# A change to a kernel

A Trainium2 kernel in raw Bass. Each change is traced through the code before it is run; then its result is given, and at the end why.

## The inputs

From the reference program:

~~~python
kernel_name = 'mk_gnn_preln_d2_gnn_r32_62fa8a'
~~~

The reference program's inputs, by name, type and shape:

~~~text
x: float32 [1250, 128]
src: int32 [20000]
dst: int32 [20000]
edge_attr_4: float32 [20000, 4]
L0_gnn_W: float32 [128, 128]
L0_gnn_b_W: float32 [128]
L0_gnn_a_src: float32 [128]
L0_gnn_a_dst: float32 [128]
L0_gnn_a_b: float32 [1]
L0_gnn_res_W: float32 [128, 128]
L0_gnn_res_b: float32 [128]
L0_gnn_Wi: float32 [384, 128]
L0_gnn_Wh_g: float32 [384, 128]
L0_gnn_bi: float32 [384]
L0_gnn_bh: float32 [384]
L1_gnn_W_edge: float32 [4, 128, 128]
L1_gnn_b_edge: float32 [4, 128]
L1_gnn_W_ih: float32 [384, 128]
L1_gnn_W_hh: float32 [384, 128]
L1_gnn_b_ih: float32 [384]
L1_gnn_b_hh: float32 [384]
~~~

## The kernel

This version passes the check below. Parts that the changes do not touch are left out, as marked.

~~~python
# ... lines 1 to 5 stand in the diff
ALU = mybir.AluOpType
ACT = mybir.ActivationFunctionType
AX = mybir.AxisListType
F32 = mybir.dt.float32
F16 = mybir.dt.float16
BF16 = mybir.dt.bfloat16
F8 = mybir.dt.float8e4
I32 = mybir.dt.int32
U16 = mybir.dt.uint16
P = 128
# ... lines 16 to 19 left out
NT = -(-N // P)
NP = NT * P
LAST = N - (NT - 1) * P
ET = -(-E // P)
EFULL = E // P
# ... lines 25 to 30 stand in the diff
SUB = WIN // 2
NW = NP // WIN
NS = NP // SUB
ETP = -(-ET // GROUP) * GROUP
assert ETP % LANE_PART == 0 and ETP % SLOW == 0
SLOTS = NW * ETP
KIND_0 = 31
CELLS = NT * WIN
HALF = CELLS // 2
# ... lines 40 to 45 left out
CHUNKS = ((0, 256), (256, 256), (512, 192), (704, 192), (896, 192), (1088, N - 1088))
NC1 = len(CHUNKS)
NG = NC1 // 2
RARE = 4
NSLOT = 26
SLOT_0 = ET - NSLOT
RARE_SPANS = ((0, 16), (13, NSLOT))
# ... lines 53 to 67 left out
B_W, A_SRC, A_DST, B_RES, B_GI, B_GH, B_IH, B_HH, B_EDGE, NB = 0, 1, 2, 3, 4, 7, 10, 13, 16, 20
def build(nc, x, src, dst, attr, W, b_W, a_src, a_dst, a_b, res_W, res_b, Wi, Wh_g, bi, bh,
          W_edge, b_edge, W_ih, W_hh, b_ih, b_hh, out):
    with ExitStack() as ctx:
        def sb(name, shape, dt):
            return ctx.enter_context(nc.sbuf_tensor(name, shape, dt))
# ... lines 74 to 77 left out
        def sems(tag, names):
            return namedtuple("Semaphores", names)(*(sem(tag + n) for n in names.split()))
        ident = sb("ident", [P, P], F32)
        diff = sb("diff", [P, P], F32)
        ones = sb("ones", [P, P], F32)
        iota = sb("iota", [P, CELLS], F16)
# ... lines 84 to 88 left out
        zero16 = sb("zero16", [P, HALF], BF16)
        power = sb("power", [P, NT], F32)
        few = sb("few", [P, 1], F32)
        ident16 = sb("ident16", [P, P], F16)
        a_rows = sb("a_rows", [P, P], F32)
        far = sb("far", [P, 1], F32)
        store = sb("store", [P, ETP * P], BF16)
        used = [0]
        def carve(shape, dt, size):
            lo, n = used[0], size * int(np.prod(shape))
            used[0] += n
            assert used[0] <= 2 * ETP * P
            v = store[:, lo // 2:(lo + n) // 2]
# ... lines 102 to 107 left out
        tmp_i = carve([4, 2, P], I32, 4)
        src_r = carve([2, P], I32, 4)
        dst_r = carve([2, P], I32, 4)
# ... lines 111 to 115 left out
        lane_hot = carve([P, ETP], BF16, 2)
        used[0] = 0
        m16 = [carve([NT, TYPES, 2, P], F16, 2) for q in range(2)]
        win_lo = sb("win_lo", [P, 2], F32)
        win_hi = sb("win_hi", [P, 2], F32)
        below = sb("below", [P, 2, NS], F32)
# ... lines 122 to 133 stand in the diff
        packed = digit_words[:, 0]
        full = digit_words[:].rearrange("p a n -> p (a n)")[:, 0:4 * TYPES * P].bitcast(F32).rearrange(
            "p (u n) -> p u n", u=2)
        tallies = sb("tallies", [P, 5 * NT * P], BF16)
        count = tallies[:, 0:2 * NT * P].bitcast(F32)
        excess = tallies[:, 2 * NT * P:3 * NT * P]
# ... lines 140 to 153 left out
        absent, s_rows, exp_a, exp_b = (scores[:, q] for q in range(4))
# ... lines 155 to 161 left out
        lane_no = exp_b[:, 0:P * LANE_PART // 2].bitcast(F16).rearrange("p (l k) -> p l k", l=P)
# ... lines 163 to 185 left out
        attn = sb("attn", [P, NT, P], F32)
# ... lines 187 to 208 left out
        by_type = spare[:, at:at + 2 * (TYPES + 1) * ETP].bitcast(F32)
        total = sb("total", [P, 2], F32)
# ... lines 211 to 215 left out
        slot_f = w_gat[:, 0:2 * NSLOT].rearrange("p (a u) -> p a u", a=2)
        slot_row = w_gat[:, 2 * NSLOT:3 * NSLOT].bitcast(I32)
        slot_dst = w_gat[:, 3 * NSLOT:3 * NSLOT + NHOT]
        slot_i = [b[:, q * NSLOT:(q + 1) * NSLOT].bitcast(I32) for b, n in ((diff, 4), (b_cols, 3)) for q in range(n)]
        slot_hot = tallies[:, 0:NHOT * RARE_W].bitcast(F16).rearrange("p (u d) -> p u d", u=NHOT)
# ... lines 221 to 227 stand in the diff
        big = ps("big", [P, 4, 512])
        small = ps("small", [P, 4, 512])
        psA, psB, psC, psD = (small[:, q] for q in range(4))
# ... lines 231 to 242 stand in the diff
        X = sems("x_", "ps sum stats mv var rstd norm hn hT_ps hT")
        F = sems("f_", "ps out")
        M = sems("m_", "rows index hots even odd near far")
        V = sems("v_", "total total_ps verdict general")
        Z = sems("z_", "plain flat lift bent start weights cells slot pair window counts sums kept biased zero nodes nodes_sb taken")
        table_rows = [nc.dram_tensor(f"messages_{q}", (TYPES * NP, 2 * P), F16) for q in range(2)]
        block = ctx.enter_context(nc.Block())
        def fwin(f):
            return f.rearrange("p (i d) -> p i d", i=NT)
        def there(n):
# ... lines 253 to 267 stand in the diff
            return (n * 2 + half) * ETP + k * SLOW + u
        def cell_banks(layer, k):
            pair = k % 2 if layer == 1 else (0, 0, 1, 0, 1)[k]
            return ((big[:, 2], big[:, 3]), (psB, psC))[pair]
# ... lines 272 to 278 left out
        def gather_bank(s, c):
            lo = start(1, c) - start(1, c // 2 * 2)
            return (psD, psA)[(NG * s + c // 2) % 2][:, lo:lo + width(1, c)]
        def nodes_bank(c):
            return big[:, c, 0:CH] if c < 2 else psA[:, 0:CH]
        @block.sync
        def _(sp):
            rest = EFULL - P
            sp.wait_ge(C.pads, 4)
# ... lines 288 to 302 left out
            def message_rows(s):
                for i in range(NT):
                    sp.wait_ge(T.lo, NT * s + i + 1)
# ... lines 306 to 324 left out
        def _(pool):
            g = nc.gpsimd
            g.memset(dst_r, PAD_DST).then_inc(C.pads, 1)
            g.memset(src_r[:, 1], 0).then_inc(C.pads, 1)
            g.memset(attr_r[:, 1], 0.0).then_inc(C.pads, 1)
            g.memset(xn[:, NT - 1], 0.0).then_inc(C.pads, 1)
            kw = dict(allow_small_or_imprecise_dtypes=True)
            g.iota(diff[:], pattern=[[1, P]], base=0, channel_multiplier=-1, **kw).then_inc(C.iota, 1)
            g.iota(iota_w[:], pattern=[[1, NS]], base=0, channel_multiplier=0, **kw).then_inc(C.iota, 1)
            g.iota(base_w[:], pattern=[[CELLS, NW]], base=0, channel_multiplier=0, **kw).then_inc(C.iota, 1)
            g.iota(row_up[:], pattern=[[P, 2]], base=1, channel_multiplier=1, **kw).then_inc(C.iota, 1)
            g.iota(row_down[:], pattern=[[-P, 2]], base=2 * P, channel_multiplier=-1, **kw).then_inc(C.iota, 1)
            g.iota(iota[:], pattern=[[1, CELLS]], base=0, channel_multiplier=0, **kw).then_inc(C.iota, 1)
            g.memset(zero16[:], 0.0).then_inc(C.const, 1)
            g.memset(power[:], -0.5).then_inc(C.const, 1)
# ... lines 340 to 345 stand in the diff
            pool.wait_ge(C.const, 5)
            norm_scale()
            pool.wait_ge(S0.bias_sb, 1)
            pool.wait_ge(E1.sq, 1)
# ... lines 350 to 353 left out
            g.tensor_tensor(edge_sq[:], edge_sq[:], edge_b[:], ALU.add).then_inc(E1.link, 1)
            pool.wait_ge(E1.link, 2)
            g.tensor_tensor(edge_q[:, 0:2], edge_sq[:, 0:2], edge_sq[:, 2:4], ALU.add).then_inc(E1.link, 1)
            pool.wait_ge(E1.link, 3)
            g.tensor_tensor(edge_q[:, 2:3], edge_q[:, 0:1], edge_q[:, 1:2], ALU.add).then_inc(E1.link, 1)
            pool.wait_ge(E1.link, 4)
            g.tensor_scalar(edge_q[:, 2:3], edge_q[:, 2:3], 1e-30, None, ALU.add).then_inc(E1.link, 1)
# ... lines 361 to 363 left out
            g.tensor_tensor(edge_b[:], be, edge_up[:, 0:1].to_broadcast([P, TYPES]), ALU.mult).then_inc(E1.bias, 1)
# ... lines 365 to 368 left out
            def slow_cells(n, J):
                pool.wait_ge(Z.window, 2 * n + 1)
# ... lines 371 to 401 left out
        def _(act):
            a = nc.scalar
            a.dma_start(wn[:, W_GAT], W).then_inc(L.w0, 16)
            a.dma_start(brow[B_W:B_W + 1], b_W.rearrange("(a d) -> a d", a=1)).then_inc(L.bias, 16)
            a.dma_start(brow[A_SRC:A_SRC + 1], a_src.rearrange("(a d) -> a d", a=1)).then_inc(L.bias, 16)
            a.dma_start(brow[A_DST:A_DST + 1], a_dst.rearrange("(a d) -> a d", a=1)).then_inc(L.bias, 16)
            a.dma_start(brow[B_RES:B_RES + 1], res_b.rearrange("(a d) -> a d", a=1)).then_inc(L.bias, 16)
            for v, at in ((bi, B_GI), (bh, B_GH), (b_ih, B_IH), (b_hh, B_HH)):
                a.dma_start(brow[at:at + 3], v.rearrange("(a d) -> a d", d=P)).then_inc(L.bias, 16)
            a.dma_start(ab_col[:], a_b.rearrange("(a b) -> a b", a=1).to_broadcast([P, 1])).then_inc(L.ab, 16)
            a.dma_start(wn[:, W_RES], res_W).then_inc(L.w1, 16)
            a.dma_start(brow[B_EDGE:B_EDGE + TYPES], b_edge).then_inc(L.bias, 16)
            for v, at, s in ((Wi, W_GI, L.w2), (Wh_g, W_GH, L.w3)):
                a.dma_start(wn[:, at:at + 3], v.rearrange("(g o) d -> o g d", o=P)).then_inc(s, 16)
            act.wait_ge(C.iota, 6)
            a.copy(lane_no, iota[:, 0:P].unsqueeze(2).to_broadcast([P, P, LANE_PART])).then_inc(C.lane_no, 1)
            act.wait_ge(S0.lanes_T, 1)
            a.copy(lanes16[:], big[:, 3, 0:ETP]).then_inc(S0.lanes16, 1)
            a.copy(fields[:, 0], big[:, 3, 0:ETP])
            act.wait_ge(S0.fields_T, 1)
            a.copy(fields[:, 2], psD[:, 0:ETP]).then_inc(S0.fields, 1)
            a.copy(fields[:, 1], psC[:, 0:ETP]).then_inc(S0.fields, 1)
            def layernorm_relu(tiles):
                for i in tiles:
                    last = a.activation(hn[:, i], xn[:, i], ACT.Relu, bias=nmr[:, i:i + 1],
# ... lines 427 to 441 stand in the diff
                    act.wait_ge(K.probs, n)
                a.activation(count[:], smallf[:, 0:NP], ACT.Copy, accum_out=total).then_inc(K.counted, 1)
            def excesses(n):
                act.wait_ge(K.counted, n + 1)
                if n > 0:
                    act.wait_ge(K.excess, n)
                a.activation(excess[:], count[:], ACT.Relu, bias=few[:, 0:1],
                             accum_out=excess_sum[:, n:n + 1]).then_inc(K.excess, 1)
            def slow_absences(J):
                act.wait_ge(K.countT, NT + J + 1)
                act.wait_ge(K.exps, J)
                a.activation(absent[:], smallf[:, 0:NP], ACT.Relu, bias=far[:, 0:1], scale=-FAR).then_inc(K.absent, 1)
            def slow_exponentials(J):
                act.wait_ge(Z.bent, J + 1)
                act.wait_ge(K.shift, J + 1)
                act.wait_ge(K.probT, NT + J)
                a.activation(exp_a[:], bent[:], ACT.Exp, bias=shift_col[:, 0:1]).then_inc(K.exps, 1)
# ... lines 459 to 463 left out
            def attn_out(n, J):
                act.wait_ge(K.recip, n + 1)
                a.activation(attn[:, bass.ds(J, 1)].rearrange("p a d -> p (a d)"), psD[:, 0:P], ACT.Copy,
                             scale=denom_r[:, 0:1]).then_inc(K.attn, 1)
# ... lines 468 to 483 stand in the diff
            act.wait_ge(S0.w_T, 1)
            a.copy(w_gat[:, 0:P], psA[:, 0:P])
            a.copy(wT[:, W_RES], psA[:, P:2 * P]).then_inc(S0.w_sb, 1)
            a.copy(bcol[:], psA[:, 2 * P:2 * P + NB]).then_inc(S0.bias_sb, 1)
            act.wait_ge(C.const, 5)
            act.wait_ge(S0.bias_sb, 1)
            a.activation(b_cols[:], ones[:], ACT.Copy, scale=bcol[:, B_W:B_W + 1]).then_inc(S0.b_cols, 1)
            act.wait_ge(C.ident, 1)
            a.activation(b_diag[:], ident[:], ACT.Copy, scale=bcol[:, B_W:B_W + 1]).then_inc(S0.b_diag, 1)
# ... lines 493 to 498 left out
            a.activation(dst_bias[:], proj[:, 3:4], ACT.Identity, bias=ab_col[:, 0:1])
            a.activation(a_rows[:], ones[:], ACT.Copy, scale=proj[:, 0:1]).then_inc(S0.folded, 1)
            for k in range(3):
                act.wait_ge(S0.w_T, 2 + k)
                a.copy(wT[:, 2 + 4 * k:6 + 4 * k], big[:, k].rearrange("p (m o) -> p m o", o=P)).then_inc(S0.w_sb, 1)
            act.wait_ge(S0.norm, 1)
# ... lines 505 to 510 stand in the diff
            a.copy(Wh[:, 0:9, 0:P].rearrange("p (b i) o -> p b i o", b=3), tiles3[:, :, :, 0:P])
            a.copy(Wh[:, 9, 0:P], psD[:, 0:P]).then_inc(S0.Wh, 1)
            a.activation(s_dst[:, 0:9].rearrange("p (b i) -> p b i", b=3), tiles3[:, :, :, P], ACT.Identity,
                         bias=dst_bias[:, 0:1])
            a.activation(s_dst[:, 9:10], psD[:, P:P + 1], ACT.Identity, bias=dst_bias[:, 0:1])
            a.activation(s_src[:, 0:9].rearrange("p (b i) -> p b i", b=3), tiles3[:, :, :, P + 1], ACT.Identity,
                         bias=proj[:, 2:3])
            a.activation(s_src[:, 9:10], psD[:, P + 1:P + 2], ACT.Identity, bias=proj[:, 2:3]).then_inc(S0.s_dst, 1)
# ... lines 519 to 524 left out
            a.activation(s_rows[:], smallf[:, 0:NP], ACT.Identity, bias=proj[:, 2:3]).then_inc(S0.s_rows, 1)
            turn(1)
            act.wait_ge(S0.s_fall, 1)
            a.activation(rise[:], s_rows[:], ACT.Exp, bias=s_back[:, 0:1], scale=RISE)
# ... lines 529 to 535 left out
            a.activation(wn[:, W_EDGE:NWT], wn[:, W_EDGE:NWT], ACT.Copy, scale=edge_up[:, 0:1]).then_inc(E1.wide, 1)
            act.wait_ge(E1.bias, 1)
# ... lines 538 to 547 left out
            def attention_in(g, c):
# ... lines 549 to 551 left out
                a.activation(aS[:, g % 2], big[:, c % 2, 0:CH], ACT.Identity,
                             bias=bcol[:, B_RES:B_RES + 1]).then_inc(G.aS, 1)
# ... lines 554 to 577 left out
            def second_h(y, c):
                act.wait_ge(X.hT_ps, y + 1)
                a.copy(h1[:, c * CH:(c + 1) * CH], big[:, c % 2, 0:CH]).then_inc(X.hT, 1)
# ... lines 581 to 628 left out
            def slow_counts(n):
                act.wait_ge(Z.window, 2 * n + 3)
# ... lines 631 to 643 left out
            def slow_step(s, parity):
                with act.Fori(0, NT) as J:
                    with act.Fori(0, TYPES) as t:
# ... lines 647 to 650 left out
                        a.copy(o[:, bass.ds(t * NP + J * P, P)], psB[:, 0:P]).then_inc(Z.kept, 1)
# ... lines 652 to 659 left out
            with act.If(flag):
# ... lines 661 to 666 left out
                a.activation(s_flat[:], s_rows[:], ACT.Copy, scale=SLOPE).then_inc(Z.flat, 1)
# ... lines 668 to 687 left out
        def _(dve):
            v = nc.vector
            n = [0]
            def link(ins):
                n[0] += 1
                ins.then_inc(S0.chain, 1)
                dve.wait_ge(S0.chain, n[0])
            dve.wait_ge(C.iota, 6)
            v.tensor_scalar(ident[:], diff[:], 0.0, None, ALU.is_equal).then_inc(C.ident, 1)
            v.tensor_scalar(ident16[:], diff[:], 0.0, UNIT, ALU.is_equal, ALU.mult).then_inc(C.ident16, 1)
            v.memset(far[:], FAR).then_inc(C.free, 1)
# ... lines 699 to 718 left out
            v.tensor_reduce(best80[:], psA[0:2 * NS, 0:2 * P], AX.X, ALU.max).then_inc(S0.best, 1)
# ... lines 720 to 726 left out
            link(v.tensor_scalar(fields_r[:, 1], notb[:, 0], float(BASE - 1), 1.0, ALU.mult, ALU.add))
            link(v.scalar_tensor_tensor(fields_r[:, 1], notb[:, 1], float(BASE ** 2 - BASE), fields_r[:, 1],
                                        ALU.mult, ALU.add))
            v.scalar_tensor_tensor(fields_r[:, 1], notb[:, 2], float(BASE ** 3 - BASE ** 2), fields_r[:, 1],
                                   ALU.mult, ALU.add).then_inc(S0.rows, 1)
# ... lines 732 to 737 left out
            last.then_inc(S0.stats, 1)
            def edge_scales():
                dve.wait_ge(E1.bound, 1)
                up, down = edge_up[:].bitcast(I32), edge_down[:, 0:1].bitcast(I32)
# ... lines 742 to 775 stand in the diff
                                       lanes16[:, k:k + LANE_PART].unsqueeze(1).to_broadcast([P, P, LANE_PART]),
                                       lane_no[:], ALU.is_equal)
            last.then_inc(S0.lanes, 1)
            def gate_biases():
                dve.wait_ge(S0.bias_sb, 1)
                for l, (gi, gh) in enumerate(((B_GI, B_GH), (B_IH, B_HH))):
                    link(v.tensor_tensor(gb[:, l, 0:2], bcol[:, gi:gi + 2], bcol[:, gh:gh + 2], ALU.add))
# ... lines 783 to 804 stand in the diff
                v.tensor_scalar(nibbles[:, 0, :, n * P:(n + 1) * P], pk, LOW_NIBBLES, None, ALU.bitwise_and)
                v.tensor_scalar(nibbles[:, 1, :, n * P:(n + 1) * P], pk, 4, LOW_NIBBLES,
                                ALU.logical_shift_right, ALU.bitwise_and).then_inc(K.digits, 1)
            def weigh(n):
                dve.wait_ge(K.counted, n + 1)
                if n == 0:
                    dve.wait_ge(S0.s_gain, 1)
                if n >= 2:
                    dve.wait_ge(K.probT, n - 1)
                v.scalar_tensor_tensor((exp_a, exp_b)[n % 2], rise[:], floors[:, n:n + 1], count[:], ALU.max,
                                       ALU.mult).then_inc(K.probs, 1)
            def slow_row_max(J):
                dve.wait_ge(K.absent, J + 1)
                dve.sem_inc(Z.taken, 1)
                v.tensor_tensor_reduce(masked[:], s_rows[:], absent[:], 1.0, LOWEST, ALU.subtract, ALU.max,
                                       top_col[:, 0:1]).then_inc(K.rowmax, 1)
                dve.wait_ge(K.rowmax, J + 1)
                sd = s_dst[:, bass.ds(J, 1)]
                v.scalar_tensor_tensor(bent[:], masked[:], s_lift[:, bass.ds(J, 1)], s_flat[:], ALU.add,
                                       ALU.max).then_inc(Z.bent, 1)
                v.scalar_tensor_tensor(logit_col[:], top_col[:], s_low[:, 0:1], sd, ALU.max, ALU.add).then_inc(K.logit, 1)
                dve.wait_ge(K.logit, J + 1)
# ... lines 827 to 830 left out
                v.scalar_tensor_tensor(shift_col[:], sd, SLOPE, lmax_col[:], ALU.mult,
                                       ALU.subtract).then_inc(K.shift, 1)
            def slow_weigh(J):
                dve.wait_ge(K.exps, J + 1)
                dve.wait_ge(K.counted, NT + J + 1)
                v.scalar_tensor_tensor(exp_a[:], exp_a[:], CEIL, count[:], ALU.min, ALU.mult).then_inc(K.probs, 1)
            def reciprocals(n):
                dve.wait_ge(K.agg, n + 1)
                v.tensor_scalar(denom[:], psD[:, P:P + 1], 1e-30, None, ALU.max).then_inc(K.denom, 1)
                dve.wait_ge(K.denom, n + 1)
# ... lines 841 to 866 stand in the diff
                    gate_biases()
                    dve.wait_ge(S0.s_rows, 1)
                    v.tensor_reduce(s_peak[:], s_rows[:], AX.X, ALU.max).then_inc(S0.s_peak, 1)
                    dve.wait_ge(S0.s_peak, 1)
                    v.tensor_scalar(s_back[:], s_peak[:], -RISE, None, ALU.mult)
                    v.tensor_scalar(floors[:], s_dst[:], s_peak[:, 0:1], -RISE, ALU.add, ALU.mult)
                    link(v.tensor_scalar(s_up[:], s_src[:], s_peak[:, 0:1], SLOPE, ALU.subtract, ALU.mult))
# ... lines 874 to 878 left out
            def totals():
                dve.wait_ge(K.counted, NT)
                dve.wait_ge(K.excess, NT)
                v.tensor_scalar(verdict[:, 2:3], rare_up[:, 0, 0:1], float(SLOT_0 + RARE_SPANS[0][1]), None, ALU.is_gt)
                for q, (lo, _) in enumerate(RARE_SPANS):
                    v.tensor_scalar(verdict[:, 3 + q:4 + q], rare_up[:, 1, q:q + 1], 2.0 * P - (SLOT_0 + lo), None,
                                    ALU.is_gt)
                v.tensor_reduce(total[:, 0:1], count_sum[:], AX.X, ALU.add)
                link(v.tensor_reduce(total[:, 1:2], excess_sum[:], AX.X, ALU.add))
                v.scalar_tensor_tensor(total[:, 1:2], s_top[:], -SLOPE * SPREAD, total[:, 1:2], ALU.is_lt,
                                       ALU.add).then_inc(V.total, 1)
# ... lines 890 to 895 left out
            def cell_front(layer, g, q, k, w, first=False):
# ... lines 897 to 904 left out
                v.scalar_tensor_tensor(vv[:, q, 0:w], cell_banks(layer, k)[1][:, 0:w], gb[:, layer, 2:3], uu[:, 0:w],
                                       ALU.add, ALU.add).then_inc(G.vv, 1)
            def cell_back(layer, lo, g, q, w):
# ... lines 908 to 910 left out
                v.tensor_tensor(dd[:, 0:w], h[:, cs], nn[:, q, 0:w], ALU.subtract).then_inc(G.dd, 1)
# ... lines 912 to 916 left out
                v.scalar_tensor_tensor(h1[:, cs], ee[:, 0:w], 0.5, nn[:, q, 0:w], ALU.mult,
                                       ALU.add).then_inc(G.h, 1)
# ... lines 919 to 922 left out
            def layer_sum(y, c):
                i = slice(2 * c, 2 * c + 2)
                dve.wait_ge(X.ps, y + 1)
                v.tensor_tensor(x1[:, i], xn[:, i], nodes_bank(c).rearrange("p (i d) -> p i d", d=P),
                                ALU.add).then_inc(X.sum, 1)
# ... lines 928 to 931 left out
            def variances(y, c):
# ... lines 933 to 938 left out
                v.tensor_scalar(var_e[:, i], mv[:, i, 1], EPS, None, ALU.add).then_inc(X.var, 1)
# ... lines 940 to 943 left out
            def features_in(s, i):
                n = NT * s + i
                dve.wait_ge(T.ps, n + 1)
                if n >= 2:
                    dve.wait_ge(T.lo, n - 1)
                v.tensor_tensor(full[:, i % 2], big[:, i % 2], edge_rows[:], ALU.add).then_inc(T.full, 1)
            def split_lo(s, i):
                dve.wait_ge(T.hi, NT * s + i + 1)
                v.tensor_tensor(m16[s % 2][:, i, :, 1], full[:, i % 2].rearrange("p (t o) -> p t o", t=TYPES),
                                m16[s % 2][:, i, :, 0], ALU.subtract).then_inc(T.lo, 1)
            def rare_slots():
                dve.wait_ge(S0.s_rows, 1)
                cell, sixths, fifths, window, lane, tile, kind = slot_i
# ... lines 957 to 972 left out
                v.scalar_tensor_tensor(slot_row, slot_f[:, 0], float(TYPES), kind, ALU.mult, ALU.add).then_inc(M.index, 1)
            def rare_hots(q):
                lo, end = RARE_SPANS[q]
# ... lines 976 to 1033 left out
            def slow_hots(n, kind):
                dve.wait_ge(Z.cells, n + 1)
                dve.sem_inc(Z.taken, 1)
                for half in range(2):
                    with dve.Fori(0, ETP // SLOW) as k:
                        for u in range(SLOW):
                            dve.wait_ge(Z.slot, slow_edges(n, half, k, u) + 1)
# ... lines 1041 to 1043 left out
                            v.tensor_scalar(lane_slot[:, u], iota[:, 0:P],
                                            fields[:, 0, bass.ds(SLOW * k + u, 1)], None,
                                            ALU.is_equal).then_inc(Z.pair, 1)
            def outputs(c):
                dve.wait_ge(F.ps, c + 1)
                v.tensor_tensor(xn[:, 2 * c:2 * c + 2], x1[:, 2 * c:2 * c + 2],
                                big[:, c % 2, 0:CH].rearrange("p (i d) -> p i d", d=P), ALU.add).then_inc(F.out, 1)
# ... lines 1051 to 1110 left out
            def slow_messages_in(c, g, q):
                dve.wait_ge(G.a_ps, g + 1)
                dve.wait_ge(G.gates, g - 1)
                v.scalar_tensor_tensor(aS[:, q], psA[:, 0:CH], edge_down[:, 1:2], biasT[:, c * CH:(c + 1) * CH],
                                       ALU.mult, ALU.add).then_inc(G.aS, 1)
            def slow_step(s, parity):
# ... lines 1117 to 1119 left out
                dve.sem_inc(Z.taken, 1)
                with dve.Fori(0, NT) as J:
                    with dve.Fori(0, TYPES) as t:
# ... lines 1123 to 1126 left out
                        v.scalar_tensor_tensor(biasT[:, bass.ts(J, P)], psB[:, P:2 * P],
                                               bcol[:, bass.ds(B_EDGE + t, 1)], biasT[:, bass.ts(J, P)],
                                               ALU.mult, ALU.add).then_inc(Z.biased, 1)
# ... lines 1130 to 1137 left out
            with dve.If(flag):
# ... lines 1139 to 1143 left out
                v.memset(by_type[:, TYPES * ETP:], 1.0).then_inc(Z.weights, 1)
# ... lines 1145 to 1170 left out
        def _(pe):
            t_ = nc.tensor
            mm = t_.matmul
            pe.wait_ge(C.ident, 1)
# ... lines 1175 to 1184 left out
            t_.transpose(psB[0:1, 0:2 * NS], best80[:], ident[0:2 * NS, 0:2 * NS]).then_inc(S0.best_T, 1)
# ... lines 1186 to 1194 left out
            pe.wait_ge(L.bias, 16 * 9)
# ... lines 1196 to 1199 left out
            t_.transpose(psA[:, 2 * P:2 * P + NB], brow[:], ident[0:NB, 0:NB]).then_inc(S0.w_T, 1)
# ... lines 1201 to 1208 left out
            mm(psA[:, 0:2], wn[:, W_GAT], bcol[:, A_SRC:A_DST + 1], start=True, stop=True, skip_group_check=True)
            mm(psA[:, 2:4], b_cols[:], bcol[:, A_SRC:A_DST + 1], start=True, stop=True,
               skip_group_check=True).then_inc(S0.proj_ps, 1)
            pe.wait_ge(S0.table, 1)
            pe.wait_ge(S0.fields, 2)
            pe.wait_ge(S0.proj, 1)
            pe.wait_ge(S0.hn, 1)
            for i in range(NT):
                last = t_.transpose(smallf[:, i * P:(i + 1) * P], hn[:, i], ident[:])
# ... lines 1218 to 1221 left out
            for i in range(NT):
                o = small[:, i // 3, i % 3 * (P + 2):(i % 3 + 1) * (P + 2)]
                mm(o, hT[:, i * P:(i + 1) * P], w_gat[:], start=True, stop=False, skip_group_check=True)
                last = mm(o[:, 0:P], ones[:], b_diag[:], start=False, stop=True, skip_group_check=True)
            last.then_inc(S0.Wh_ps, 1)
            def score_rows():
                pe.wait_ge(S0.Wh, 1)
                pe.wait_ge(S0.s_dst, 1)
# ... lines 1230 to 1257 stand in the diff
                    pe.wait_ge(K.probsb, n - 1)
                else:
                    pe.wait_ge(S0.s_rows, 1)
                for i in range(NT):
                    for q in range(TYPES):
                        last = mm(smallf[:, i * P:(i + 1) * P], A8[:, q // 2, i, n * P:(n + 1) * P, q % 2], ident16[:],
                                  start=(q == 0), stop=(q == TYPES - 1), skip_group_check=True)
                last.then_inc(K.countT, 1)
            def prob_turn(n, counted):
                pe.wait_ge(K.probs, n + 1)
                if not isinstance(n, int):
                    pe.wait_ge(K.absent, counted - NT)
                pe.wait_ge(K.counted, counted)
                e = exp_b if isinstance(n, int) and n % 2 else exp_a
                for i in range(NT):
                    last = t_.transpose(smallf[:, i * P:(i + 1) * P], e[:, i * P:(i + 1) * P], ident[:])
                last.then_inc(K.probT, 1)
            def aggregate(n):
                pe.wait_ge(K.probsb, n + 1)
                if later(n):
                    pe.wait_ge(K.attn, n)
                for i in range(NT):
                    last = mm(psD[:, 0:P + 1], probT[:, i * P:(i + 1) * P], Wh[:, i], start=(i == 0),
                              stop=(i == NT - 1), skip_group_check=True)
                last.then_inc(K.agg, 1)
            def edge_weights():
                pe.wait_ge(E1.wide, 1)
                for t in range(TYPES):
                    last = t_.transpose(psD[:, t * P:(t + 1) * P], wn[:, W_EDGE + t], ident[:])
                last.then_inc(E1.w_T, 1)
            def edge_biases():
# ... lines 1289 to 1301 stand in the diff
                    count_turn(J - 1)
# ... lines 1303 to 1315 stand in the diff
                    edge_weights()
                if J == 2:
                    edge_biases()
                    pe.wait_ge(E1.rows, 1)
                    pe.wait_ge(S0.gained, 1)
            def gates_h(layer, g, c, k):
# ... lines 1322 to 1324 left out
                mm(bank_n[:, CH:CH + w], wT[:, wh + 2], h, start=True, stop=True, skip_group_check=True)
                mm(bank_rz[:, 0:w], wT[:, wh], h, start=True, stop=False, skip_group_check=True)
                mm(bank_rz[:, CH:CH + w], wT[:, wh + 1], h, start=False, stop=False, skip_group_check=True)
            def gates_x(layer, g, c, k, q):
# ... lines 1329 to 1332 left out
                mm(bank_rz[:, 0:w], wT[:, wx], a, start=False, stop=True, skip_group_check=True)
                mm(bank_n[:, 0:w], wT[:, wx + 2], a, start=True, stop=True, skip_group_check=True)
                mm(bank_rz[:, CH:CH + w], wT[:, wx + 1], a, start=False, stop=True,
                   skip_group_check=True).then_inc(G.gates, 1)
# ... lines 1337 to 1339 left out
            def residual(c, attended):
                pe.wait_ge(K.attn, attended)
                mm(big[:, c % 2, 0:CH], wT[:, W_RES], hT[:, c * CH:(c + 1) * CH], start=True, stop=False,
                   skip_group_check=True)
                for i in range(2):
                    last = mm(big[:, c % 2, i * P:(i + 1) * P], attn[:, 2 * c + i], ident[:], start=False, stop=(i == 1),
                              skip_group_check=True)
# ... lines 1347 to 1370 left out
            def gather(s, p, tiles):
                lo, w = start(1, 2 * p), width(1, 2 * p) + width(1, 2 * p + 1)
# ... lines 1373 to 1375 left out
                for i in tiles:
                    pe.wait_ge(T.lo, NT * s + i + 1)
# ... lines 1378 to 1387 left out
            def rare_gather(s, q):
                if q == 0:
                    bank_free(s, RARE // 2)
                lo, end = RARE_SPANS[q]
# ... lines 1392 to 1396 left out
                for u in range(lo, end):
                    for part in range(2):
                        last = mm(gather_bank(s, RARE + q), rows16[:, u, part],
                                  slot_hot[:, HOTS_AT[q] + u, 0:width(1, RARE + q)],
                                  start=(u == lo and part == 0), stop=(u == end - 1 and part == 1),
                                  skip_group_check=True)
                last.then_inc(G.a_ps, 1)
            def dense_rare(s):
                bank_free(s, RARE // 2)
                for i in range(NT):
                    pe.wait_ge(T.lo, NT * s + i + 1)
                    for part in range(2):
                        for t in range(TYPES):
                            lo, w = CHUNKS[RARE]
# ... lines 1411 to 1416 left out
            pe.wait_ge(K.evac, NW)
# ... lines 1418 to 1446 left out
            pe.wait_ge(V.total, 1)
            mm(psA[:, 0:2], ones[:], total[:], start=True, stop=True,
               skip_group_check=True).then_inc(V.total_ps, 1)
# ... lines 1450 to 1479 left out
            pe.sem_inc(G.turn, 1)
            def slow_window(n):
                for half in range(2):
                    pe.wait_ge(Z.counts, n + 1)
                    for b in range(2):
                        mm(big[:, 2 * half + b, 0:HALF], zero16[:, 0:P], zero16[:], start=True, stop=False,
                           skip_group_check=True)
                    with pe.Fori(0, ETP // SLOW) as k:
                        for u in range(SLOW):
                            pe.wait_ge(Z.pair, slow_edges(n, half, k, u) + 1)
# ... lines 1490 to 1493 left out
                            last.then_inc(Z.slot, 1)
# ... lines 1495 to 1497 left out
                    last.then_inc(Z.window, 1)
            def slow_count_turn(n, J):
# ... lines 1500 to 1503 left out
                last.then_inc(K.countT, 1)
# ... lines 1505 to 1557 left out
            def slow_step(s, parity):
# ... lines 1559 to 1587 left out
                pe.sem_inc(G.turn, 1)
# ... lines 1589 to 1603 left out
            with pe.If(flag):
                pe.wait_ge(T.lo, NT)
                mm(psA[:, 0:2], zero16[:, 0:P], zero16[:, 0:2], start=True, stop=True,
                   skip_group_check=True).then_inc(Z.start, 1)
# ... lines 1608 to 1641 left out
def kernel(**inputs):
# ... lines 1643 to 1647 left out
    for name in INPUTS:
        a = np.ascontiguousarray(inputs[name])
        arrays["in_" + name] = a
        args.append(nc.dram_tensor("in_" + name, a.shape, mybir.dt.from_np(a.dtype), kind="ExternalInput").ap())
    o = nc.dram_tensor("out_0", (N, P), F32, kind="ExternalOutput").ap()
    build(nc, *args, o)
    return run(nc, [arrays], core_ids=[0]).results[0]["out_0"]
~~~

## The check

Each version is built for the chip and then run in the instruction-level simulator with its race detector on. The run must end, and the outputs must be finite and agree with the reference within bounds. A version can fail by a data race, a semaphore race, a deadlock, NaN or inf, wrong values, a read of memory that it has not written, or a refusal by the build. The simulator fills memory that was never written with NaN and refuses most reads of bytes that still belong to an earlier tile. The race detector takes semaphore waits and drains, with what follows from them, as order. Queue order serves between TensorE's matmuls and transposes, except in the row-tile case below; on another engine it does not order a compute instruction's write after an earlier compute instruction's read, whatever the distance. It also counts as data races, when nothing orders them, two engines on one PSUM bank and 32-partition quadrant, reads included; two matmuls from different row tiles of one tiling mode into one bank and quadrant; and two Pool instructions in which different Q7 cores both read or both write the same 16 partitions, the cores being counted from each operand's start partition. A wait on an engine's compute instruction covers its earlier compute instructions. Most reads of SBUF or PSUM bytes last written under another tensor's name are refused, padding included.

## Change 1, to the kernel above

~~~diff
--- before.py
+++ after.py
@@ -1,5 +1,6 @@
 from contextlib import ExitStack
 from collections import namedtuple
+from itertools import accumulate, groupby
 import numpy as np
 import concourse.bass as bass
 from concourse import mybir
@@ -25,6 +26,10 @@
 EREST = E - EFULL * P
 GROUP = 4
 RING = 2 * GROUP
+TILES = (27, 13, 10, 9, 8, 7, 7, 7, 6, 6, 6, 6) + 8 * (5,) + 2 * (5, 4) + 15 * (4,) + (1,)
+HOTS_BEFORE = (0, *accumulate(TILES))
+AHEAD = 63
+CELL_SETS = 4
 SLOW = 5
 LANE_PART = 20
 WIN = 64
@@ -122,12 +127,13 @@
         above = sb("above", [P, 2, NS], F32)
         ranks = sb("ranks", [P, 2, 2, NS], F32)
         best80 = sb("best80", [2 * NS, 1], F32)
-        rg_i = sb("rg_i", [1, 2, NW], I32)
-        rg_f = sb("rg_f", [1, 2, NW, 2], F32)
-        rg_n = sb("rg_n", [1, 3, NW], F32)
-        table = sb("table", [1, NW], I32)
+        limits = sb("limits", [1, NS], F32)
+        begin = sb("begin", [1, 2, NT, 4], F32)
+        ahead = sb("ahead", [1, NT, 4], F32)
+        words = sb("words", [1, 2, NT], I32)
+        table = sb("table", [1, NT], I32)
         fields = sb("fields", [P, 3, ETP], F32)
-        cell_w = sb("cell_w", [P, 2, ETP], F32)
+        cell_w = sb("cell_w", [P, CELL_SETS, ETP], F32)
         cell_hot = sb("cell_hot", [P, 6, CELLS], BF16)
         half_hot = cell_hot[:].rearrange("p u c -> p (u c)")[:, 0:RING * HALF].rearrange("p (u c) -> p u c", u=RING)
         digit_words = sb("digit_words", [P, 2, NT * P], U16)
@@ -221,7 +227,7 @@
         general = sb("general", [1, 1], I32)
         wn = sb("wn", [P, NWT, P], F32)
         wT = sb("wT", [P, NWT, P], F32)
-        brow = sb("brow", [NB, P], F32)
+        brow = attn[0:NB, NT - 1]
         bcol = sb("bcol", [P, NB], F32)
         gb = sb("gb", [P, 2, 4], F32)
         x1 = wn[:, 0:NT]
@@ -231,12 +237,12 @@
         smallf = small[:].rearrange("p b c -> p (b c)")
         bigf = big[:].rearrange("p b c -> p (b c)")
         L = sems("ld_", "attr src dst x w0 w1 w2 w3 w4 w5 w6 bias ab out")
-        C = sems("c_", "iota pads const ident ident16 free lane_no")
+        C = sems("c_", "limits iota pads const ident ident16 free lane_no")
         S0 = sems("s0_", "chain lane_rows lanes_T lanes16 rows ranks ranks_T best best_T table fields_T fields b_diag "
                   "w_T w_sb bias_sb hn stats var rstd norm lanes "
                   "h_T h_sb b_cols proj_ps proj folded Wh_ps Wh s_ps s_rows s_dst s_peak s_up s_fall s_gain gained")
         E1 = sems("e_", "sq link bound scale bias wide w_T w_sb spread rows_ps rows")
-        K = sems("k_", "cellw taken pair slot window evac digits countT absent counted excess rowmax logit "
+        K = sems("k_", "cellw pair slot evac digits countT absent counted excess rowmax logit "
                  "lmax shift exps probs probT probsb agg denom recip attn")
         G = sems("g_", "a_ps aS gates rz z uu vv n dd ee h turn")
         T = sems("t_", "ps full hi lo")
@@ -253,15 +259,21 @@
             return not isinstance(n, int) or 0 <= n < NT
         def later(n, k=1):
             return not isinstance(n, int) or n >= k
-        def edge_tiles(eng, j, ahead):
-            word = eng.value_load(table[0:1, j:j + 1], min_val=0, max_val=65536 * (ETP + 1))
-            first, second, tiles = eng.snap(word & 255), eng.snap((word >> 8) & 255), eng.snap(word >> 16)
-            total = eng.alloc_register()
-            eng.reg_mov(total, ahead + 2 * tiles)
-            return (first, second, tiles, ahead), eng.snap(total, min_val=0, max_val=4 * NS * ETP)
-        def sub_tile(first, k):
-            return nc.s_assert_within(first + k, 0, ETP - GROUP, skip_runtime_bounds_check_because=
-                                      "first is a tile of edges, and the groups from it on end within ETP")
+        def tile_ranges(eng, J):
+            word = eng.value_load(table[0:1, J:J + 1], min_val=0, max_val=(1 << 26) - 1)
+            first = eng.snap(word & 255)
+            starts = [first]
+            for shift in (8, 14, 20):
+                starts.append(eng.snap(first + ((word >> shift) & AHEAD)))
+            return (starts[0:2], starts[2:4])
+        def window_hots(j, starts):
+            for b, first in enumerate(starts):
+                before = HOTS_BEFORE[2 * j + b]
+                for lo in range(0, TILES[2 * j + b], 2):
+                    tiles = [nc.s_assert_within(first + u, 0, ETP - 1, skip_runtime_bounds_check_because=
+                                                "a start plus its tiles ends within ETP")
+                             for u in range(lo, min(lo + 2, TILES[2 * j + b]))]
+                    yield b, before + lo, tiles
         def slow_tile(s, J, t):
             return NT + (s * NT + J) * TYPES + t
         def slow_edges(n, half, k, u):
@@ -340,6 +352,9 @@
             g.memset(few[:], 1.0 - BASE).then_inc(C.const, 1)
             g.memset(ones[:], 1.0).then_inc(C.const, 1)
             g.memset(Wh[:, :, P:P + 1], 1.0).then_inc(C.const, 1)
+            for n, run in groupby(range(NS), lambda w: TILES[w]):
+                run = list(run)
+                g.memset(limits[:, run[0]:run[-1] + 1], float(ETP - n)).then_inc(C.limits, len(run))
             def norm_scale():
                 pool.wait_ge(S0.var, 1)
                 g.tensor_tensor(rstd[:], var_e[:], power[:], ALU.pow).then_inc(S0.rstd, 1)
@@ -427,15 +442,16 @@
                                         scale=rstd[:, i:i + 1])
                 return last
             def evac(J, half):
-                act.wait_ge(K.window, 2 * J + half + 1)
+                act.wait_ge(K.slot, HOTS_BEFORE[2 * (2 * J + half + 1)])
                 if J > 0:
                     act.wait_ge(K.digits, J)
                 o = packed.rearrange("p (i d) -> p i d", i=NT)[:, :, half * WIN:(half + 1) * WIN]
                 a.copy(o.rearrange("p i (b d) -> p b i d", b=2),
                        big[:, 2 * half:2 * half + 2, 0:HALF].rearrange("p b (i d) -> p b i d", d=SUB)
                        ).then_inc(K.evac, 1)
-            def window_cells(j, half):
-                a.activation(cell_w[:, half], fields[:, 2], ACT.Copy, bias=-float(CELLS * j)).then_inc(K.cellw, 1)
+            def window_cells(j):
+                a.activation(cell_w[:, j % CELL_SETS], fields[:, 2], ACT.Copy,
+                             bias=-float(CELLS * j)).then_inc(K.cellw, 1)
             def counts_out(n, total=None):
                 act.wait_ge(K.countT, n + 1)
                 if later(n):
@@ -468,16 +484,16 @@
             def turn(J):
                 if there(J - 1):
                     evac(J - 1, 1)
-                    if there(J):
-                        window_cells(2 * J + 1, 1)
+                    if 2 * J + 3 < NW:
+                        window_cells(2 * J + 3)
                 if there(J - 3):
                     probs_out(J - 3)
                 if there(J - 4):
                     attn_out(J - 4, J - 4)
                 if there(J):
                     evac(J, 0)
-                if there(J + 1):
-                    window_cells(2 * J + 2, 0)
+                if 2 * J + 4 < NW:
+                    window_cells(2 * J + 4)
                 if there(J - 1):
                     counts_out(J - 1, count_sum[:, J - 1:J])
                     excesses(J - 1)
@@ -505,6 +521,9 @@
             layernorm_relu(range(NT)).then_inc(S0.hn, 1)
             act.wait_ge(S0.h_T, 1)
             a.copy(hT[:], smallf[:, 0:NP]).then_inc(S0.h_sb, 1)
+            act.wait_ge(S0.fields, 1)
+            for j in range(CELL_SETS):
+                window_cells(j)
             act.wait_ge(S0.Wh_ps, 1)
             act.wait_ge(S0.folded, 1)
             tiles3 = small[:, 0:3, 0:3 * (P + 2)].rearrange("p b (i o) -> p b i o", o=P + 2)
@@ -742,34 +761,30 @@
                 link(v.tensor_scalar(edge_up[:], edge_q[:, 3:4], ROOM, None, ALU.mult))
                 link(v.tensor_scalar(up, up, 23, 23, ALU.logical_shift_right, ALU.logical_shift_left))
                 v.tensor_scalar(down, up, -1.0, float(263 << 23), ALU.mult, ALU.add).then_inc(E1.scale, 1)
-            def window_cells(j, half):
-                v.tensor_scalar(cell_w[:, half], fields[:, 2], -float(CELLS * j), None, ALU.add).then_inc(K.cellw, 1)
             dve.wait_ge(S0.stats, 1)
             v.tensor_scalar(var_e[:], mv[:, :, 1], EPS, None, ALU.add).then_inc(S0.var, 1)
             dve.wait_ge(S0.best_T, 1)
             dve.wait_ge(C.const, 5)
-            up, down = (psB[0:1, q * NS:(q + 1) * NS].rearrange("p (w b) -> p w b", b=2) for q in range(2))
-            begin, tiles_of, room = rg_f[:, 0], rg_n[:, 0], rg_n[:, 1]
+            dve.wait_ge(C.limits, NS)
+            up, down = (psB[0:1, q * NS:(q + 1) * NS] for q in range(2))
+            flat_begin = begin[:].rearrange("p q a b -> p q (a b)")
             part = CHUNKS[RARE][0] // SUB
             v.tensor_reduce(rare_up[:], psB[0:1, 0:2 * NS].rearrange("p (q w) -> p q w", q=2)[:, :, part:]
                             .rearrange("p q (a w) -> p q a w", a=2), AX.X, ALU.max)
-            link(v.tensor_scalar(rg_f[:, 1], down, -1.0, 2.0 * P, ALU.mult, ALU.add))
-            link(v.tensor_tensor(begin, rg_f[:, 1], up, ALU.min))
-            link(v.tensor_tensor(rg_f[:, 1], up, begin, ALU.subtract))
-            link(v.tensor_tensor(rg_n[:, 2], rg_f[:, 1, :, 0], rg_f[:, 1, :, 1], ALU.max))
-            link(v.tensor_scalar(rg_i[:, 0], rg_n[:, 2], GROUP - 1.0, None, ALU.add))
-            link(v.tensor_scalar(rg_i[:, 1], rg_i[:, 0], 2, None, ALU.logical_shift_right))
-            link(v.tensor_scalar(tiles_of, rg_i[:, 1], 1.0, float(GROUP), ALU.max, ALU.mult))
-            link(v.tensor_scalar(room, tiles_of, -1.0, float(ETP), ALU.mult, ALU.add))
-            link(v.tensor_tensor(begin, begin, room.unsqueeze(2).to_broadcast([1, NW, 2]), ALU.min))
-            link(v.scalar_tensor_tensor(rg_n[:, 2], begin[:, :, 1], 256.0, begin[:, :, 0], ALU.mult, ALU.add))
-            v.scalar_tensor_tensor(table[:], tiles_of, 65536.0, rg_n[:, 2], ALU.mult, ALU.add).then_inc(S0.table, 1)
-            dve.wait_ge(S0.fields, 2)
-            window_cells(0, 0)
-            window_cells(1, 1)
+            link(v.tensor_scalar(flat_begin[:, 0], down, -1.0, 2.0 * P, ALU.mult, ALU.add))
+            link(v.tensor_tensor(flat_begin[:, 0], flat_begin[:, 0], up, ALU.min))
+            link(v.tensor_tensor(flat_begin[:, 1], flat_begin[:, 0], limits[:], ALU.min))
+            link(v.tensor_tensor(ahead[:], begin[:, 1], begin[:, 1, :, 0:1].to_broadcast([1, NT, 4]), ALU.subtract))
+            link(v.tensor_scalar(ahead[:], ahead[:], 0.0, float(AHEAD), ALU.max, ALU.min))
+            v.scalar_tensor_tensor(words[:, 0], ahead[:, :, 1], 256.0, begin[:, 1, :, 0], ALU.mult, ALU.add)
+            link(v.scalar_tensor_tensor(ahead[:, :, 0], ahead[:, :, 3], float(AHEAD + 1), ahead[:, :, 2],
+                                        ALU.mult, ALU.add))
+            link(v.tensor_scalar(words[:, 1], ahead[:, :, 0], float(1 << 14), None, ALU.mult))
+            v.tensor_tensor(table[:], words[:, 0], words[:, 1], ALU.bitwise_or).then_inc(S0.table, 1)
             dve.wait_ge(S0.rstd, 1)
             v.scalar_tensor_tensor(nmr[:], mv[:, :, 0], -1.0, rstd[:], ALU.mult, ALU.mult).then_inc(S0.norm, 1)
             dve.wait_ge(S0.lanes16, 1)
+            dve.wait_ge(S0.fields, 2)
             dve.wait_ge(C.lane_no, 1)
             for k in range(0, ETP, LANE_PART):
                 last = v.tensor_tensor(lane_hot[:, :, k:k + LANE_PART],
@@ -783,22 +798,17 @@
                     v.tensor_scalar(gb[:, l, 0:2], gb[:, l, 0:2], 0.5, None, ALU.mult)
                     v.tensor_copy(gb[:, l, 2:3], bcol[:, gi + 2:gi + 3])
                     link(v.tensor_scalar(gb[:, l, 3:4], bcol[:, gh + 2:gh + 3], 0.5, None, ALU.mult))
-            def one_hots(j, half, tiles_of):
-                first, second, tiles, ahead = tiles_of
+            def one_hots(j, starts):
                 dve.wait_ge(K.cellw, j + 1)
-                dve.sem_inc(K.taken, 1)
-                with dve.Fori(0, tiles, GROUP) as k:
-                    before = dve.snap(ahead + 2 * k)
-                    for b, begin in enumerate((first, second)):
-                        tile = sub_tile(begin, k)
-                        for u in range(0, GROUP, 2):
-                            dve.wait_ge(K.slot, before + b * GROUP + u + 2)
-                            for q in (u, u + 1):
-                                last = v.tensor_scalar(half_hot[:, b * GROUP + q], iota[:, b * HALF:(b + 1) * HALF],
-                                                       cell_w[:, half, bass.ds(tile + q, 1)],
-                                                       fields[:, 1, bass.ds(tile + q, 1)],
-                                                       ALU.is_equal, ALU.mult)
-                            last.then_inc(K.pair, 2)
+                for b, before, tiles in window_hots(j, starts):
+                    end = before + len(tiles)
+                    if end > RING:
+                        dve.wait_ge(K.slot, end - RING)
+                    for q, tile in enumerate(tiles):
+                        last = v.tensor_scalar(half_hot[:, (before + q) % RING], iota[:, b * HALF:(b + 1) * HALF],
+                                               cell_w[:, j % CELL_SETS, bass.ds(tile, 1)],
+                                               fields[:, 1, bass.ds(tile, 1)], ALU.is_equal, ALU.mult)
+                    last.then_inc(K.pair, len(tiles))
             def read_digits(n):
                 dve.wait_ge(K.evac, 2 * n + 2)
                 pk = packed.rearrange("p (i d) -> p i d", i=NT)
@@ -841,26 +851,21 @@
                 if later(n):
                     dve.wait_ge(K.attn, n)
                 v.reciprocal(denom_r[:], denom[:]).then_inc(K.recip, 1)
-            def next_range(j):
-                if j < NW:
-                    ranges[j], ends[j] = edge_tiles(dve, j, ends[j - 1])
             def turn(J):
                 if there(J):
-                    one_hots(2 * J, 0, ranges[2 * J])
+                    one_hots(2 * J, ranges[J][0])
                 if there(J - 1):
                     read_digits(J - 1)
                 if there(J):
-                    one_hots(2 * J + 1, 1, ranges[2 * J + 1])
+                    one_hots(2 * J + 1, ranges[J][1])
+                if there(J + 1):
+                    ranges[J + 1] = tile_ranges(dve, J + 1)
+                if there(J - 1):
+                    weigh(J - 1)
                 if there(J - 3):
                     reciprocals(J - 3)
-                if there(J - 1):
-                    weigh(J - 1)
-                next_range(2 * J + 2)
-                next_range(2 * J + 3)
             dve.wait_ge(S0.table, 1)
-            ranges, ends = {}, {-1: 0}
-            next_range(0)
-            next_range(1)
+            ranges = {0: tile_ranges(dve, 0)}
             for J in range(NT):
                 turn(J)
                 if J == 0:
@@ -1230,28 +1235,19 @@
                 for lo, hi in spans():
                     last = mm(smallf[:, lo:hi], a_rows[:], hT[:, lo:hi], start=True, stop=True)
                 last.then_inc(S0.s_ps, 1)
-            def window(j, half, tiles_of):
+            def window(j, half, starts):
                 if later(j, 2):
                     pe.wait_ge(K.evac, j - 1)
-                for b in range(2):
-                    mm(big[:, 2 * half + b, 0:2], zero16[:, 0:P], zero16[:, 0:2], start=True, stop=False,
-                       skip_group_check=True)
-                first, second, tiles, ahead = tiles_of
-                with pe.Fori(0, tiles, GROUP) as k:
-                    before = pe.snap(ahead + 2 * k)
-                    for b, begin in enumerate((first, second)):
-                        tile = sub_tile(begin, k)
-                        for u in range(0, GROUP, 2):
-                            pe.wait_ge(K.pair, before + b * GROUP + u + 2)
-                            for q in (u, u + 1):
-                                last = mm(big[:, 2 * half + b, 0:HALF],
-                                          lane_hot[:, :, bass.ds(tile + q, 1)].rearrange("p l a -> p (l a)"),
-                                          half_hot[:, b * GROUP + q], start=False, stop=False, skip_group_check=True)
-                            last.then_inc(K.slot, 2)
-                for b in range(2):
-                    last = mm(big[:, 2 * half + b, 0:2], zero16[:, 0:P], zero16[:, 0:2], start=False, stop=True,
-                              skip_group_check=True)
-                last.then_inc(K.window, 1)
+                for b, before, tiles in window_hots(j, starts):
+                    end = before + len(tiles)
+                    pe.wait_ge(K.pair, end)
+                    for q, tile in enumerate(tiles):
+                        u = before + q - HOTS_BEFORE[2 * j + b]
+                        last = mm(big[:, 2 * half + b, 0:HALF],
+                                  lane_hot[:, :, bass.ds(tile, 1)].rearrange("p l a -> p (l a)"),
+                                  half_hot[:, (before + q) % RING], start=(u == 0),
+                                  stop=(u == TILES[2 * j + b] - 1), skip_group_check=True)
+                    last.then_inc(K.slot, len(tiles))
             def count_turn(n):
                 pe.wait_ge(K.digits, n + 1)
                 if n >= 2:
@@ -1289,13 +1285,10 @@
                 pe.wait_ge(E1.w_sb, 1)
                 pe.wait_ge(E1.spread, 1)
                 mm(psD, ones[:], spread.rearrange("p t o -> p (t o)"), start=True, stop=True).then_inc(E1.rows_ps, 1)
-            ahead = [0]
-            def next_window(j, half):
-                tiles_of, ahead[0] = edge_tiles(pe, j, ahead[0])
-                window(j, half, tiles_of)
             def turn(J):
                 if there(J):
-                    next_window(2 * J, 0)
+                    lower, upper = tile_ranges(pe, J)
+                    window(2 * J, 0, lower)
                 if J == 0:
                     score_rows()
                 if there(J - 1):
@@ -1303,13 +1296,12 @@
                 if there(J - 3):
                     aggregate(J - 3)
                 if there(J):
-                    next_window(2 * J + 1, 1)
+                    window(2 * J + 1, 1, upper)
                 if there(J - 2):
                     prob_turn(J - 2, min(J, NT))
             pe.wait_ge(S0.lanes, 1)
             pe.wait_ge(C.ident16, 1)
             pe.wait_ge(S0.w_sb, 4)
-            pe.sem_inc(K.slot, RING)
             for J in range(NT):
                 turn(J)
                 if J == 1:
~~~

### Trace

1. The diff, in order.
- Imports `accumulate, groupby`.
- Adds `TILES`, `HOTS_BEFORE`, `AHEAD`, `CELL_SETS`.
- Replaces `rg_i/rg_f/rg_n` with `limits, begin, ahead, words`; `table` becomes [1, NT]; `cell_w` grows from 2 to 4 sets.
- `brow` becomes a view of `attn`.
- Adds semaphore `C.limits`; drops `K.taken`, `K.window`.
- `edge_tiles/sub_tile` become `tile_ranges/window_hots`.
- Pool memsets `limits`.
- ACT: `evac` waits on `K.slot`; `window_cells` is called with new j, four of them early.
- DVE: new table arithmetic, `S0.fields` wait moved, `one_hots` unrolled, `weigh` moved before `reciprocals`.
- PE: `window` unrolled, zero matmuls and `sem_inc(K.slot, RING)` removed.

2. Constants. `Wh[:, 9]` as the last tile gives NT = 10, so NP = 1280, NW = 20, SUB = 32, NS = 40, HALF = 320. `TILES` has 12+8+4+15+1 = 40 entries and sums to 112+40+18+60+1 = 231. `HOTS_BEFORE` has 41 entries, so index 2*(19+1) = 40 is valid. One matmul writes 320 fp32 columns, inside one bank.

3. `limits`. The groupby runs are 27, 13, 10, 9, 8, 7×3, 6×4, 5×9, 4, 5, 4×16, 1; the lengths sum to 40. Each increments `C.limits` by its length, and DVE waits `C.limits, NS`. These memsets stand before Pool's `pool.wait_ge(S0.var, 1)`, so they depend on nothing of DVE's table. All write partition 0, on disjoint columns. Every byte is written before `ALU.min` reads it.

4. Table arithmetic. Each tensor op that reads a previous result is preceded by a `link`. The exception is `words[:, 0]`, unlinked; the next op writes `ahead[:, :, 0]` and reads columns 2 and 3, while `words[:, 0]` reads column 1, so bytes are disjoint. The final `bitwise_or` follows two links, which also cover `words[:, 0]`. Only one operand at a time is in PSUM (`down`, then `up`). Both `or` inputs are int32.

5. Does the packing survive fp32? `words[:, 0]` is at most 63*256+255 = 16383. `ahead[:, :, 0]` is at most 4095, times 2^14 is below 2^26 but has only 12 significant bits, so exact. Shifts 8, 14, 20 recover columns 1, 2, 3. The bit fields do not overlap provided the first start is under 256, which the old `word & 255` encoding also needed.

6. Can a clamped start run past ETP? A positive clamp to 63 only lowers a start. A negative difference raised to 0 gives start = first ≤ ETP − TILES[4J]. In every group of four the first entry is the largest, (5,4,5,4) included, so start + tiles ≤ ETP. The asserted 0..ETP−1 holds. A start too early or too late can miss edges; these lower the counted total, which `totals()` sums into the verdict for the general path. The left-out lines hide the final comparison. Extra tiles add nothing, because `is_equal` against `iota` rejects other windows' cells.

7. The ring. Window 0, b=0: before = 0, 2, …, 26, the last of length 1; K.pair reaches 27. First reuse: before = 8, end = 10, DVE waits K.slot ≥ 2, which PE raises after hots 0 and 1. Odd point: before = 27, end = 29, wait 21; K.slot goes 20 to 22, needing K.pair 22, while DVE has already posted 27. No cycle. Last: before = 230, end = 231, wait 223. PE waits K.pair ≥ end before its matmuls and reads the same slot `(before + q) % RING`. Removing the initial `RING` credit is matched by `if end > RING`.

8. PSUM. `start=(u == 0)` covers all 320 columns, so each group clears its bank and overwrites; the Trainium skill says the first matmul of a group must carry that flag. The two b groups have separate banks. Before window j, PE waits `K.evac, j - 1`, which is evacuation of j−2 in the same half. `evac` waits for HOTS_BEFORE through window j: J=0 half 0 gives 40, half 1 gives 59, J=9 half 1 gives 231. PE alone increments K.slot, so no collision with a reader is left.

9. `cell_w` reuse. ACT writes j = 0..3 early after `act.wait_ge(S0.fields, 1)`, whose first increment follows `fields[:, 2]`. Turn 0 writes 4, turn 1 writes 5 and 6, turn 7 writes 17 and 18, turn 8 writes 19: in order, 20 in all, matching `K.cellw, j + 1`. Is DVE still reading the old set? Turn 1 writes j=5 into set 1 after `evac(0, 1)`; that waits on PE, which waited K.pair for all of window 1's hots, hence DVE's reads. Likewise j=4 follows `evac(0, 0)`. Ordered through semaphores.

10. Moved wait. DVE takes `S0.fields, 2` before the lane loop and therefore before `one_hots` reads `fields[:, 1]`. Nothing printed between the old and new places reads fields.

11. Swapped `weigh` and `reciprocals`: a deadlock? At DVE turn J, `weigh(J-1)` needs K.counted J. ACT turn J reaches `counts_out(J-1)` through evac(J−1,1), probs_out(J−3), attn_out(J−4), evac(J,0). attn_out(J−4) needs K.recip from DVE turn J−1; evac(J,0) needs `read_digits(J-1)`, already issued. PE's `count_turn(J-1)` needs probs_out(J−3) only. None needs `reciprocals(J-3)`. The buffers are distinct, and `denom_r` still waits K.attn.

12. Startup. ACT's four cell sets precede `S0.Wh_ps` and wait only on its own copies. PE runs window 0, then score_rows, then window 1; DVE can stall on window 1's ring until ACT has posted `S0.Wh` and `S0.s_dst`, both ahead of turn 0. No wait closes a loop.

13. `brow` in `attn[0:NB, NT - 1]`: nine DMAs, matched by `L.bias, 16 * 9`, land before the transpose. ACT writes that attn row only at attn_out(9), long after `act.wait_ge(S0.w_T, 1)`. The bytes keep the name `attn`. Whether a left-out line uses attn as early scratch cannot be seen.

14. `zero16`: PE's first reads now come in the slow path. PE has waited `S0.table`, behind DVE's `C.const, 5`, so the memset is ordered. The slow writers of `cell_hot` follow `read_digits(9)`, which waits K.evac 20 and thus every matmul.

15. Space: small tensors go from 800 to 760 B, `brow` gives back 512 B, and `cell_w` gains 8·ETP bytes. Growth is small.

16. Weighing: no printed line leaves a race, stall or wrong start. The riskiest access is ACT's rewrite of a `cell_w` set, closed by `act.wait_ge(K.slot, HOTS_BEFORE[2 * (2 * J + half + 1)])`. Remaining doubt lies in left-out users of `attn` and register-addressed slices. The forecast is a pass.

Verdict before the run: it passes the check (chance of passing: 79 in 100).

### Result

The version passed the check. It also gave the right result on a Trainium2 chip.

## Why change 1 passed

A near version failed with a data race:

~~~text
RaceCondition: Single-core race (core 0)
WRITE(store) without proper synchronization with prior op READ(store) which is PE instruction #6, but this WRITE is only synchronized with PE instructions through #5.
Prior Instruction I-7095 :  PE Matmult wait:S[s0_rows]>=1 out=[dt.float32@small_set+1536:[[2048, 128], [1, 128]]] in=[dt.float32@ident_set:[[128, 128], [1, 128]], dt.float32@store_set+4096:[[10240, 128], [1, 128]]] start_tensor_calc=True stop_tensor_calc=True is_transpose=True tile_size=(128, 128) tile_position=(0, 0) 
[cut]
~~~

From that version to this one:

~~~diff
--- before.py
+++ after.py
@@ -785,4 +785,5 @@
             v.scalar_tensor_tensor(nmr[:], mv[:, :, 0], -1.0, rstd[:], ALU.mult, ALU.mult).then_inc(S0.norm, 1)
             dve.wait_ge(S0.lanes16, 1)
+            dve.wait_ge(S0.fields, 2)
             dve.wait_ge(C.lane_no, 1)
             for k in range(0, ETP, LANE_PART):
~~~

The delicate place is the reuse of `store`. `lane_hot` is carved from it over earlier scratch, and PE's field transposes still read that scratch. Before the change, `dve.wait_ge(S0.fields, 2)` stood ahead of DVE's `window_cells(0, 0)`, and so also ahead of the lane loop. The change deletes those DVE calls and keeps the wait directly before the loop.

The chain is PE's transposes, then `S0.fields_T`, then ACT's copies of `psD` and `psC`, each adding one to `S0.fields`. A value of 2 therefore means PE has finished reading.

The near version lacks only that line. Of the waits left right before the loop, `S0.lanes16` follows `S0.lanes_T`, and `C.lane_no` follows an ACT copy made before that; neither covers the field transposes. The message agrees: the write is synchronised "only" through PE instruction #5, while #6, a transpose that waited on `s0_rows`, still reads `store`. Its output, `small_set+1536`, is the start of `psD` (3 × 512). The message's cut hides the writing instruction; it is likely the first `lane_hot` compare.

The deciding rule comes from the check and the message: a write must be ordered after another engine's earlier read by a wait. The Trainium skill likewise calls engines independent processors that synchronise only through semaphores. The version with the wait passed in the simulator and was right on the chip; the near version on a chip is not run.

The trace in hindsight. The forecast was right, but its reason for the deciding line was incomplete. Step 10 places `S0.fields, 2` before the lane loop, then justifies it only by reads of `fields[:, 1]`; it never asks what `lane_hot` overwrites in `store`. Steps 7 to 9 close the ring, PSUM and `cell_w` reuse from printed lines. Recounted: 40 entries summing to 231, `HOTS_BEFORE` values 40, 59 and 231, last ring wait 223, and 800 against 760 B all hold. One clause is too strong: step 11 says that `count_turn(J-1)` needs `probs_out(J−3)` only, but it first waits `K.digits`, and in the first two turns it waits `S0.s_rows` in place of `K.probsb`. The conclusion of step 11 stands, since `read_digits(J-1)` is issued before `weigh(J-1)`. Step 13 on early scratch in `attn`, step 14 on slow writers of `cell_hot` and step 6 on the verdict rested on left-out lines. The pass shows no failure from them on the tested inputs.

To carry over. When a change removes the code that a wait seemed to serve, check whether the wait also ordered a later write into reused scratch after another engine's reads, not only the reads of the buffer it is named for.
